# A change to a kernel

A Trainium2 kernel in Tile for eight cores. Each change is traced through the code before it is run; then its result is given, and at the end why.

## The inputs

From the reference program:

~~~python
kernel_name = 'mk_macaron_d1_jaxref_r4_4f53df'
~~~

The reference program's inputs, by name, type and shape, before any split over the cores:

~~~text
L0_attn_x: bfloat16 [8, 2048, 256]
L0_attn_Uq: bfloat16 [8, 32, 32]
L0_attn_Vq: bfloat16 [8, 32, 32]
L0_attn_bq: bfloat16 [8, 32]
L0_attn_Uk: bfloat16 [8, 32, 32]
L0_attn_Vk: bfloat16 [8, 32, 32]
L0_attn_bk: bfloat16 [8, 32]
L0_attn_Uv: bfloat16 [8, 32, 32]
L0_attn_Vv: bfloat16 [8, 32, 32]
L0_attn_bv: bfloat16 [8, 32]
L0_ffn_w_router: bfloat16 [256]
L0_ffn_W_qkv: bfloat16 [768, 256]
L0_ffn_W_out: bfloat16 [256, 256]
L0_ffn_g1: bfloat16 [256]
L0_ffn_g2: bfloat16 [256]
L0_ffn_W1: bfloat16 [682, 256]
L0_ffn_W2: bfloat16 [682, 256]
L0_ffn_W3: bfloat16 [256, 682]
~~~

## The kernel

This version passes the check below.

~~~python
import numpy as np
import concourse.bass as bass
import concourse.tile as tile
from concourse import mybir
BF = mybir.dt.bfloat16
F16 = mybir.dt.float16
F32 = mybir.dt.float32
I32 = mybir.dt.int32
ACT = mybir.ActivationFunctionType
ALU = mybir.AluOpType
AX = mybir.AxisListType
P = 128
T = 2048
D = 256
NT = 16
NX = 270
ALLC = ("core_a", "core_b", "hbm")
def input_shard_spec():
    return {"L0_attn_x": (ALLC, None, None)}
def kernel(tc, ins, outs):
    Kern(tc, ins, outs).run()
class Kern:
    def __init__(self, tc, ins, outs):
        self.tc, self.nc = tc, tc.nc
        self.ins = {k[3:]: v for k, v in ins.items()}
        self.out = outs[0]
    SHARED = {"f_P16": "g0", "rv15": "g0", "f_Pb": "g1", "rvf": "g1", "ub": "g4", "f_u": "g4", "wqkv": "g5", "AmT": "g5", "tk_j1": "g6", "f_q0p": "g6", "tk_j2": "g7", "f_q1p": "g7", "xn": "g2", "hn2": "g2", "xnT": "g3", "base": "g3", "raw": "rv"}
    def st(self, shape, dt, name, bufs=None):
        return self.sb.tile(shape, dt, name=name, tag=self.SHARED.get(name, name), bufs=bufs or 1)
    def pm(self, shape, dt=F32, name="pm"):
        return self.psm.tile(shape, dt, name=name, tag="m")
    def psc(self, shape, dt=F32):
        return self.pss.tile(shape, dt, name="sc", tag="sc")
    def copy(self, dst, src, act):
        if act:
            self.nc.scalar.activation(dst, src, ACT.Copy)
        else:
            self.nc.vector.tensor_copy(out=dst, in_=src)
    def rsqrt(self, y, v, shape, tag, steps=3):
        nc = self.nc
        t = self.st(shape, F32, "rs_t" + tag, bufs=2)
        ti = self.st(shape, I32, "rs_i" + tag, bufs=2)
        nc.vector.tensor_scalar(out=ti[:], in0=v.bitcast(I32), scalar1=1, scalar2=None, op0=ALU.logical_shift_right)
        nc.vector.tensor_scalar(out=y.bitcast(I32), in0=ti[:], scalar1=-1.0, scalar2=float(0x5F3759DF), op0=ALU.mult, op1=ALU.add)
        for _ in range(steps):
            nc.vector.scalar_tensor_tensor(out=t[:], in0=y, scalar=-0.5, in1=y, op0=ALU.mult, op1=ALU.mult)
            nc.vector.tensor_tensor(out=t[:], in0=t[:], in1=v, op=ALU.mult)
            nc.vector.scalar_tensor_tensor(out=y, in0=t[:], scalar=1.5, in1=y, op0=ALU.add, op1=ALU.mult)
    def split3(self, dst, src, shape, tag, n=3):
        nc = self.nc
        r = self.st(shape, F32, "sp" + tag, bufs=2)
        cur = src
        for i in range(n):
            nc.vector.tensor_copy(out=dst(i), in_=cur)
            if i < n - 1:
                nc.vector.tensor_tensor(out=r[:], in0=cur, in1=dst(i), op=ALU.subtract)
                cur = r[:]
    def run(self):
        tc, nc = self.tc, self.nc
        with (
            tc.tile_pool(name="sb", bufs=1) as self.sb,
            tc.psum_pool(name="psm", bufs=2) as self.psm,
            tc.psum_pool(name="pss", bufs=2) as self.pss,
            tc.psum_pool(name="psa", bufs=2) as self.psa,
        ):
            self.load()
            self.stats1()
            self.stream()
            self.ffn2()
    def load(self):
        tc, nc, st, ins = self.tc, self.nc, self.st, self.ins
        x = ins["attn_x"][0].rearrange("(p t) d -> p t d", p=P)
        self.xe = xe = st([P, NT, NX], BF, "xe")
        for i in range(4):
            (nc.sync if i % 2 == 0 else nc.scalar).dma_start(out=xe[:, 4 * i : 4 * i + 4, 0:D], in_=x[:, 4 * i : 4 * i + 4, :])
        i128 = np.eye(P, dtype=np.float32)
        tri = np.triu(np.ones((P, P), np.float32), 1)
        row = np.broadcast_to(np.arange(1, P + 1, dtype=np.float32), (P, P))
        pc = np.arange(P, dtype=np.float32)[:, None]
        blk = (np.arange(P)[:, None] // 32 == np.arange(4)[None, :]).astype(np.float32)
        ids = np.stack([np.broadcast_to(pc, (P, NT)), np.broadcast_to(np.arange(NT, dtype=np.float32), (P, NT))], 2).reshape(P, 32)
        dl = -(np.arange(P)[:, None] % 32 == np.arange(4)[None, :]).astype(np.float32)
        tbl = np.concatenate([i128, tri, row, pc, pc + 1, blk, ids, dl], 1).astype(np.float32)
        W = tbl.shape[1]
        dr = nc.inline_tensor(np.ascontiguousarray(tbl), name="ctab")
        self.ct = ct = st([P, W], F32, "ct")
        nc.sync.dma_start(out=ct[:], in_=dr[:, :])
        self.idf = ct[:, 0:P]
        self.cp, self.cp1 = ct[:, 384:385], ct[:, 385:386]
        blk4 = ct[:, 386:390]
        self.dl = ct[:, 422:426]
        self.wb = wb = st([P, D], BF, "wb")
        nc.scalar.dma_start(out=wb[:], in_=ins["ffn_w_router"][:].partition_broadcast(P))
        uv = st([P, 6, 2, 32], BF, "uv")
        for i, n in enumerate(("Uq", "Vq", "Uk", "Vk", "Uv", "Vv")):
            (nc.sync, nc.scalar)[i % 2].dma_start(out=uv[:, i], in_=ins["attn_" + n][:, :, :].rearrange("(c j) o r -> (j o) c r", c=2))
        bqk_b = st([P, 4], BF, "bqk_b")
        nc.sync.dma_start(out=bqk_b[:, 0:2], in_=ins["attn_bq"][:, :].rearrange("(c j) o -> (j o) c", c=2))
        nc.scalar.dma_start(out=bqk_b[:, 2:4], in_=ins["attn_bk"][:, :].rearrange("(c j) o -> (j o) c", c=2))
        self.bvb = bvb = st([P, D], BF, "bvb")
        nc.sync.dma_start(out=bvb[:], in_=ins["attn_bv"][:, :].rearrange("h o -> (h o)").partition_broadcast(P))
        gb = st([P, 4], BF, "gb")
        nc.sync.dma_start(out=gb[:, 0:2], in_=ins["ffn_g1"][:].rearrange("(c p) -> p c", p=P))
        nc.scalar.dma_start(out=gb[:, 2:4], in_=ins["ffn_g2"][:].rearrange("(c p) -> p c", p=P))
        wqkv = st([P, 6, D], BF, "wqkv")
        nc.sync.dma_start(out=wqkv[:], in_=ins["ffn_W_qkv"][:, :].rearrange("(c p) d -> p c d", p=P))
        wout = st([P, 2, D], BF, "wout")
        nc.scalar.dma_start(out=wout[:], in_=ins["ffn_W_out"][:, :].rearrange("(c p) d -> p c d", p=P))
        raw = st([P, 4608], BF, "raw")
        w12 = raw[:, 0:3072].rearrange("p (i c d) -> p i c d", i=2, c=6)
        nc.gpsimd.memset(w12[:, :, 5, :], 0.0)
        for i, n in enumerate(("ffn_W1", "ffn_W2")):
            nc.sync.dma_start(out=w12[:, i, 0:5], in_=ins[n][0:640, :].rearrange("(c p) d -> p c d", p=P))
            nc.scalar.dma_start(out=w12[0:42, i, 5], in_=ins[n][640:682, :])
        w3 = raw[:, 3072:4608].rearrange("p (c d) -> p c d", c=2)
        nc.gpsimd.memset(w3[:, :, 682:768], 0.0)
        nc.sync.dma_start(out=w3[:, :, 0:682], in_=ins["ffn_W3"][:, :].rearrange("(c p) d -> p c d", p=P))
        self.idb = st([P, P], BF, "idb")
        nc.vector.tensor_copy(out=self.idb[:], in_=self.idf)
        self.trib = st([P, P], BF, "trib")
        nc.vector.tensor_copy(out=self.trib[:], in_=ct[:, 128:256])
        self.rowb = st([P, P], BF, "rowb")
        nc.vector.tensor_copy(out=self.rowb[:], in_=ct[:, 256:384])
        self.onesb = st([P, P], BF, "onesb")
        nc.vector.memset(self.onesb[:], 1.0)
        self.ones16 = st([P, 16], F32, "ones16")
        nc.vector.memset(self.ones16[:], 1.0)
        nc.vector.tensor_copy(out=xe[:, :, 268:270], in_=ct[:, 390:422].rearrange("p (t two) -> p t two", two=2))
        self.bqk = st([P, 4], F32, "bqk")
        nc.vector.tensor_copy(out=self.bqk[:], in_=bqk_b[:])
        self.g = st([P, 4], F32, "g")
        nc.vector.tensor_copy(out=self.g[:], in_=gb[:])
        junk = st([P, D], F32, "junk", bufs=2)
        self.rc = rc = st([P, 2], F32, "rc")
        nc.vector.scalar_tensor_tensor(out=junk[:], in0=wb[:], scalar=1.0, in1=wb[:], op0=ALU.mult, op1=ALU.mult, accum_out=rc[:, 0:1])
        nc.vector.tensor_reduce(out=rc[:, 1:2], in_=wb[:], axis=AX.X, op=ALU.add)
        wn = st([P, 1], F32, "wn")
        wr = st([P, 1], F32, "wr")
        nc.vector.tensor_scalar(out=wn[:], in0=rc[:, 0:1], scalar1=1e-12, scalar2=None, op0=ALU.add)
        self.rsqrt(wr[:], wn[:], [P, 1], "w")
        bnd = st([P, 1], F32, "bnd")
        nc.vector.scalar_tensor_tensor(out=bnd[:], in0=wn[:], scalar=16.02, in1=wr[:], op0=ALU.mult, op1=ALU.mult)
        self.tw = tw = st([P, 5], F32, "tw")
        self.td = td = st([P, 4], F32, "td")
        for i in range(5):
            nc.vector.tensor_scalar(out=tw[:, i : i + 1], in0=bnd[:], scalar1=2.0 / 128 ** (i + 1), scalar2=None, op0=ALU.mult)
        for i in range(4):
            nc.vector.scalar_tensor_tensor(out=td[:, i : i + 1], in0=self.cp, scalar=tw[:, i + 1 : i + 2], in1=tw[:, i : i + 1], op0=ALU.mult, op1=ALU.subtract)
        self.lo0 = st([P, 1], F32, "lo0")
        nc.vector.tensor_scalar(out=self.lo0[:], in0=bnd[:], scalar1=-1.0, scalar2=None, op0=ALU.mult)
        self.thr0 = st([P, 1], F32, "thr0")
        nc.vector.scalar_tensor_tensor(out=self.thr0[:], in0=self.cp, scalar=tw[:, 0:1], in1=self.lo0[:], op0=ALU.mult, op1=ALU.add)
        ub = st([P, 6, 2, 4, 32], BF, "ub")
        for i in range(6):
            nc.gpsimd.tensor_tensor(
                out=ub[:, i], in0=uv[:, i].unsqueeze(2).to_broadcast([P, 2, 4, 32]),
                in1=blk4.unsqueeze(1).unsqueeze(3).to_broadcast([P, 2, 4, 32]), op=ALU.mult)
        self.wat = st([P, 3, 2, P], F16, "wat")
        for i in range(3):
            pt = self.pm([P, 2, P], BF)
            for c in range(2):
                nc.tensor.transpose(pt[:, c], ub[:, 2 * i, c].rearrange("p j r -> p (j r)"), self.idb[:])
            ut = st([P, 2, P], BF, "ut", bufs=2)
            nc.vector.tensor_copy(out=ut[:], in_=pt[:])
            pw = self.pm([P, 2, P])
            for c in range(2):
                nc.tensor.matmul(pw[:, c], ub[:, 2 * i + 1, c].rearrange("p j r -> p (j r)"), ut[:, c], start=True, stop=True)
            nc.vector.tensor_copy(out=self.wat[:, i], in_=pw[:])
        self.wqk = st([P, 2, 2, 16, 32], BF, "wqk")
        nc.gpsimd.memset(self.wqk[:], 0.0)
        self.wv = st([P, 2, D], BF, "wv")
        self.wo = st([P, 2, D], BF, "wo")
        self.w12t = st([P, 2, 2, 768], BF, "w12t")
        self.w3t = st([P, 6, D], BF, "w3t")
        k = 0
        def ev(dst, src, mul=None):
            nonlocal k
            k += 1
            if k % 2:
                nc.scalar.activation(dst, src, ACT.Copy, scale=mul or 1.0)
            elif mul:
                nc.vector.tensor_scalar(out=dst, in0=src, scalar1=mul, scalar2=None, op0=ALU.mult)
            else:
                nc.vector.tensor_copy(out=dst, in_=src)
        def tr(dst_src):
            pt = self.pm([P, 8, P], BF)
            for j, (_, s) in enumerate(dst_src):
                nc.tensor.transpose(pt[:, j], s, self.idb[:])
            return pt
        def ffn_weights():
            for i in range(2):
                yield
                pt = tr([(0, wqkv[:, 2 * i + oc, ic * P : ic * P + P]) for ic in range(2) for oc in range(2)])
                for ic in range(2):
                    ev(self.wqk[:, i, ic, :, 0:16], pt[:, 2 * ic : 2 * ic + 2].rearrange("p a (h e) -> p (a h) e", e=16))
            pt = tr([(0, wqkv[:, 4 + oc, ic * P : ic * P + P]) for ic in range(2) for oc in range(2)]
                    + [(0, wout[:, oc, ic * P : ic * P + P]) for ic in range(2) for oc in range(2)])
            ev(self.wv[:], pt[:, 0:4].rearrange("p (a b) e -> p a (b e)", a=2))
            ev(self.wo[:], pt[:, 4:8].rearrange("p (a b) e -> p a (b e)", a=2))
            yield
            for i in range(2):
                for ic in range(2):
                    pt = tr([(0, w12[:, i, oc, ic * P : ic * P + P]) for oc in range(6)])
                    ev(self.w12t[:, i, ic], pt[:, 0:6].rearrange("p a e -> p (a e)"))
                    yield
            for half in range(2):
                pt = tr([(0, w3[:, oc, (3 * half + j) * P : (3 * half + j) * P + P]) for j in range(3) for oc in range(2)])
                ev(self.w3t[:, 3 * half : 3 * half + 3], pt[:, 0:6].rearrange("p (a b) e -> p a (b e)", b=2), mul=0.5)
                yield
        self.ffn_weights = ffn_weights
    def row_stats(self, x, tiles, act_tiles, mv, dot, tag):
        nc, st = self.nc, self.st
        s12 = st([P, NT, 2], F32, "s12" + tag)
        nx0 = st([P, NT], F32, "nx0" + tag)
        for t in act_tiles:
            nc.gpsimd.tensor_scalar(out=nx0[:, t : t + 1], in0=x(t)[:, 0:1], scalar1=-1.0, scalar2=None, op0=ALU.mult)
        for t in tiles:
            xr = x(t)
            if t in act_tiles:
                for i, f in enumerate((ACT.Identity, ACT.Square)):
                    ja = st([P, D], F32, "junka", bufs=2)
                    nc.scalar.activation(ja[:], xr, f, bias=nx0[:, t : t + 1], accum_out=s12[:, t, i : i + 1])
            else:
                bs = st([P, 6], F32, "bs", bufs=4)
                nc.vector.bn_stats(out=bs[:], in_=xr)
                nc.vector.bn_aggr(out=mv[:, t, :], in_=bs[:])
            junk = st([P, D], F32, "junk", bufs=2)
            nc.vector.scalar_tensor_tensor(out=junk[:], in0=xr, scalar=1.0, in1=self.wb[:], op0=ALU.mult, op1=ALU.mult, accum_out=dot[:, t : t + 1])
        if act_tiles:
            a0, a1 = act_tiles[0], act_tiles[-1] + 1
            step = act_tiles[1] - act_tiles[0]
            sl = slice(a0, a1, step)
            nc.vector.tensor_scalar(out=s12[:, sl, 0], in0=s12[:, sl, 0], scalar1=1.0 / D, scalar2=None, op0=ALU.mult)
            nc.vector.tensor_tensor(out=mv[:, sl, 0], in0=s12[:, sl, 0], in1=nx0[:, sl], op=ALU.subtract)
            nc.vector.tensor_tensor(out=mv[:, sl, 1], in0=s12[:, sl, 0], in1=s12[:, sl, 0], op=ALU.mult)
            nc.vector.scalar_tensor_tensor(out=mv[:, sl, 1], in0=s12[:, sl, 1], scalar=1.0 / D, in1=mv[:, sl, 1], op0=ALU.mult, op1=ALU.subtract)
    def ln_score(self, q4, mv, dot, n, tag):
        nc, st = self.nc, self.st
        ve = st([P, n], F32, "lf_ve" + tag, bufs=2)
        m, r, s = (q4[:, i, :] for i in (0, 1, 3))
        nc.vector.tensor_scalar(out=ve[:], in0=mv[:, :, 1], scalar1=1e-5, scalar2=None, op0=ALU.add)
        u = st([P, n], F32, "lf_u" + tag, bufs=2)
        nc.vector.scalar_tensor_tensor(out=u[:], in0=mv[:, :, 0], scalar=self.rc[:, 1:2], in1=dot[:], op0=ALU.mult, op1=ALU.subtract)
        self.rsqrt(r, ve[:], [P, n], tag)
        nc.vector.scalar_tensor_tensor(out=s, in0=u[:], scalar=-1.0, in1=r, op0=ALU.mult, op1=ALU.mult)
        nc.vector.tensor_copy(out=m, in_=mv[:, :, 0])
    def ln_rms(self, q4, mv, n, tag):
        nc, st = self.nc, self.st
        r, rh = q4[:, 1, :], q4[:, 2, :]
        u = st([P, n], F32, "lf_u" + tag, bufs=2)
        w = st([P, n], F32, "lf_w" + tag, bufs=2)
        nc.vector.tensor_tensor(out=w[:], in0=r, in1=r, op=ALU.mult)
        nc.vector.tensor_tensor(out=w[:], in0=w[:], in1=mv[:, :, 1], op=ALU.mult)
        nc.vector.tensor_scalar(out=w[:], in0=w[:], scalar1=1e-6, scalar2=None, op0=ALU.add)
        self.rsqrt(u[:], w[:], [P, n], tag)
        nc.vector.tensor_tensor(out=rh, in0=u[:], in1=r, op=ALU.mult)
    def stats1(self):
        nc, st = self.nc, self.st
        mv = st([P, NT, 2], F32, "mv")
        dot = st([P, NT], F32, "dot")
        self.row_stats(lambda t: self.xe[:, t, 0:D], range(NT), list(range(1, NT, 2)), mv, dot, "A")
        self.q4 = q4 = st([P, 4, NT], F32, "q4")
        self.ln_score(q4, mv, dot, NT, "A")
        a = st([P, NT], F32, "a1")
        v1 = st([P, NT], F32, "v1")
        c = st([P, NT], F32, "c1")
        nc.vector.tensor_scalar(out=a[:], in0=q4[:, 1, :], scalar1=0.5, scalar2=1.0, op0=ALU.mult, op1=ALU.add)
        nc.vector.tensor_tensor(out=v1[:], in0=a[:], in1=a[:], op=ALU.mult)
        nc.vector.tensor_tensor(out=v1[:], in0=v1[:], in1=mv[:, :, 1], op=ALU.mult)
        nc.vector.tensor_scalar(out=v1[:], in0=v1[:], scalar1=1e-5, scalar2=None, op0=ALU.add)
        self.rsqrt(c[:], v1[:], [P, NT], "A")
        nc.vector.tensor_tensor(out=c[:], in0=c[:], in1=a[:], op=ALU.mult)
        self.xn = xn = st([P, NT, D], F16, "xn")
        nmc = st([P, NT], F32, "nmc")
        nc.vector.scalar_tensor_tensor(out=nmc[:], in0=q4[:, 0, :], scalar=-1.0, in1=c[:], op0=ALU.mult, op1=ALU.mult)
        def norm(t):
            if t in (3, 4, 5, 6, 7):
                nc.scalar.activation(xn[:, t], self.xe[:, t, 0:D], ACT.Identity, scale=c[:, t : t + 1], bias=nmc[:, t : t + 1])
            else:
                e = nc.vector if t in (15, 0, 1, 2) else nc.gpsimd
                e.tensor_scalar(out=xn[:, t], in0=self.xe[:, t, 0:D], scalar1=q4[:, 0, t : t + 1], scalar2=c[:, t : t + 1], op0=ALU.subtract, op1=ALU.mult)
        self.norm = norm
        self.mv = mv
    def topk(self, s, background=None):
        nc, st = self.nc, self.st
        sa = [self.psc([P, 8, P]) for _ in range(2)]
        for t in range(NT):
            nc.tensor.matmul(sa[t // 8][:, t % 8], s[:, t : t + 1].to_broadcast([P, P]), self.idf, start=True, stop=True)
        if background:
            background()
        tw, td = self.tw, self.td
        lo, thr = self.lo0, self.thr0
        for it in range(4):
            j1 = st([P, 1024], BF, "tk_j1")
            j2 = st([P, 1024], BF, "tk_j2")
            c1 = st([P, 1], F32, "tk_c1", bufs=2)
            c2 = st([P, 1], F32, "tk_c2", bufs=2)
            nc.scalar.activation(j2[:], sa[1][:].rearrange("p a b -> p (a b)"), ACT.Sign, scale=-1.0, bias=thr[:], accum_out=c2[:])
            nc.vector.tensor_scalar(out=j1[:], in0=sa[0][:].rearrange("p a b -> p (a b)"), scalar1=thr[:], scalar2=None, op0=ALU.is_gt, op1=ALU.add, accum_out=c1[:])
            kc = st([P, 1], F32, "tk_kc", bufs=2)
            nc.vector.tensor_scalar(out=kc[:], in0=c1[:], scalar1=-1.0, scalar2=128.0 - 512.0, op0=ALU.mult, op1=ALU.add)
            ind = st([P, 1], BF, "tk_ind", bufs=2)
            nc.vector.scalar_tensor_tensor(out=ind[:], in0=c2[:], scalar=-0.5, in1=kc[:], op0=ALU.mult, op1=ALU.is_ge)
            pn = self.pm([P, 1])
            nc.tensor.matmul(pn[:], self.onesb[:], ind[:], start=True, stop=True)
            l1 = st([P, 1], F32, "tk_l1", bufs=2)
            nc.vector.scalar_tensor_tensor(out=l1[:], in0=tw[:, it : it + 1], scalar=-1.0 if it < 3 else -4.0, in1=lo[:], op0=ALU.mult, op1=ALU.add)
            ci = st([P, 1], F32, "tk_ci", bufs=2)
            nc.vector.tensor_tensor(out=ci[:], in0=lo[:], in1=td[:, it : it + 1], op=ALU.add)
            if it < 3:
                thr = st([P, 1], F32, "tk_thr", bufs=2)
                nc.vector.scalar_tensor_tensor(out=thr[:], in0=pn[:], scalar=tw[:, it : it + 1], in1=ci[:], op0=ALU.mult, op1=ALU.add)
            lo = st([P, 1], F32, "tk_lo", bufs=2)
            nc.vector.scalar_tensor_tensor(out=lo[:], in0=pn[:], scalar=tw[:, it : it + 1], in1=l1[:], op0=ALU.mult, op1=ALU.add)
        m = st([P, NT], BF, "tk_m", bufs=2)
        nc.vector.tensor_scalar(out=m[:], in0=s, scalar1=lo[:], scalar2=None, op0=ALU.is_gt)
        return m
    def scan(self, m, n):
        nc, st = self.nc, self.st
        sc = st([P, NT], BF, "px_s", bufs=2)
        nc.vector.tensor_tensor_scan(out=sc[:, 0:n], data0=self.ones16[:, 0:n], data1=m[:, 0:n], initial=0.0, op0=ALU.mult, op1=ALU.add)
        return sc
    def onehot(self, slot, name, eng):
        sel = self.st([P, NT, P], BF, name)
        for t in range(NT):
            eng[t % len(eng)].tensor_scalar(out=sel[:, t], in0=self.rowb[:], scalar1=slot[:, t : t + 1], scalar2=None, op0=ALU.is_equal)
        return sel
    def select1(self):
        nc, st = self.nc, self.st
        m = self.topk(self.q4[:, 3, :], lambda: [self.norm(t) for t in [15] + list(range(15))])
        sc = self.scan(m, 15)
        pp = self.pm([P, 3])
        nc.tensor.matmul(pp[:, 0:1], self.trib[:], sc[:, 14:15], start=True, stop=True)
        nc.tensor.matmul(pp[:, 1:2], self.trib[:], m[:, 15:16], start=True, stop=True)
        nc.tensor.matmul(pp[:, 2:3], self.onesb[:], sc[:, 14:15], start=True, stop=True)
        pf = st([P, 3], F32, "s1_pf")
        nc.vector.tensor_copy(out=pf[:], in_=pp[:])
        slot = st([P, NT], F32, "slot")
        slb = st([P, NT], BF, "slb")
        nc.vector.tensor_scalar(out=slot[:, 0:15], in0=sc[:, 0:15], scalar1=pf[:, 0:1], scalar2=None, op0=ALU.add)
        nc.vector.tensor_scalar(out=slot[:, 15:16], in0=pf[:, 1:2], scalar1=pf[:, 2:3], scalar2=1.0, op0=ALU.add, op1=ALU.add)
        mf = st([P, NT], F32, "mf")
        nc.vector.scalar_tensor_tensor(out=mf[:], in0=slot[:], scalar=128.5, in1=m[:], op0=ALU.is_lt, op1=ALU.mult)
        nc.vector.tensor_tensor(out=slb[:], in0=slot[:], in1=mf[:], op=ALU.mult)
        um = st([P, NT], F32, "um")
        nc.vector.tensor_scalar(out=um[:], in0=mf[:], scalar1=-1.0, scalar2=1.0, op0=ALU.mult, op1=ALU.add)
        self.rk = rk = st([P, 1], F32, "rk15")
        nc.vector.tensor_tensor(out=rk[:], in0=self.cp1, in1=pf[:, 1:2], op=ALU.subtract)
        nc.vector.tensor_scalar(out=rk[:], in0=rk[:], scalar1=um[:, 15:16], scalar2=mf[:, 15:16], op0=ALU.mult, op1=ALU.subtract)
        self.slot = slot
        nc.vector.tensor_tensor(out=slot[:], in0=slot[:], in1=mf[:], op=ALU.mult)
        self.slb, self.um = slb, um
        self.Am = st([P, 15, P], BF, "Am")
        self.Dm = st([P, 15, P], BF, "Dm")
        self.xnT = st([P, 2, T], F16, "xnT")
        self.QT = st([P, 2, T], F16, "QT")
        self.KT = st([P, 2, T], F16, "KT")
        self.V = st([P, NT, 8, 33], F16, "V")
        nc.gpsimd.memset(self.V[:, :, :, 32:33], 1.0)
    def perm_block(self, b):
        nc = self.nc
        n = min(4, 15 - 4 * b)
        (nc.gpsimd if b else nc.vector).tensor_tensor(
            out=self.Dm[:, 4 * b : 4 * b + n], in0=self.idb[:].unsqueeze(1).to_broadcast([P, n, P]),
            in1=self.um[:, 4 * b : 4 * b + n].unsqueeze(2).to_broadcast([P, n, P]), op=ALU.mult)
        pb = self.pm([P, 4, P])
        for j in range(n):
            nc.tensor.matmul(pb[:, j], self.slb[:, 4 * b + j : 4 * b + j + 1].to_broadcast([P, P]), self.idb[:], start=True, stop=True)
        nc.vector.tensor_scalar(out=self.Am[:, 4 * b : 4 * b + n], in0=pb[:, 0:n], scalar1=self.rk[:], scalar2=None, op0=ALU.is_equal)
    def permute(self, b, c, act):
        nc = self.nc
        n = min(4, 15 - 4 * b)
        pt = self.pm([P, 4, P])
        cs = slice(c * P, c * P + P)
        nc.tensor.matmul(pt[:, 0:n], self.xn[:, 15, cs], self.Am[:, 4 * b : 4 * b + n], start=True, stop=False, skip_group_check=True)
        for j in range(n):
            nc.tensor.matmul(pt[:, j], self.xn[:, 4 * b + j, cs], self.Dm[:, 4 * b + j], start=False, stop=j == n - 1, skip_group_check=True)
        self.copy(self.xnT[:, c, 512 * b : 512 * b + n * P].rearrange("p (a e) -> p a e", e=P), pt[:, 0:n], act)
    def proj_qk(self, i, c, s0, s1, act):
        nc = self.nc
        dst = (self.QT, self.KT)[i]
        pq = self.pm([P, 512])
        nc.tensor.matmul(pq[:, 0 : s1 - s0], self.wat[:, i, c], self.xnT[:, c, s0:s1], start=True, stop=True)
        b = self.bqk[:, 2 * i + c : 2 * i + c + 1]
        if act:
            nc.scalar.activation(dst[:, c, s0:s1], pq[:, 0 : s1 - s0], ACT.Identity, bias=b)
        else:
            nc.vector.tensor_scalar(out=dst[:, c, s0:s1], in0=pq[:, 0 : s1 - s0], scalar1=b, scalar2=None, op0=ALU.add)
    def proj_v(self, c, t0, n, act):
        nc = self.nc
        pv = self.pm([P, 4, P])
        for j in range(n):
            t = t0 + j
            nc.tensor.matmul(pv[:, j], self.xnT[:, c, t * P : t * P + P], self.wat[:, 2, c], start=True, stop=True)
        self.copy(self.V[:, t0 : t0 + n, 4 * c : 4 * c + 4, 0:32], pv[:, 0:n].rearrange("p t (h e) -> p t h e", e=32), act)
    def stream(self):
        nc, st = self.nc, self.st
        self.mv2 = st([P, NT, 2], F32, "mv2")
        self.dot2 = st([P, NT], F32, "dot2")
        self.q42 = st([P, 4, NT], F32, "q42")
        self.xe2 = st([P, NT, NX], F16, "xe2")
        self.x2 = st([P, NT, D], F32, "x2")
        self.tid = st([P, NT], F32, "tid")
        self.part = {}
        self.acc = {}
        self.pend = []
        self.select1()
        first = [(0, 0), (0, 1), (1, 0), (1, 1), (0, 2), (0, 3), (1, 2), (1, 3)] + [(2, hp) for hp in range(4)]
        rest = [(3, hp) for hp in range(4)]
        lead = [(0, 0, kt) for kt in range(15)]
        units = [(qb, hp, kt) for qb, hp in first[1:] for kt in range(15)]
        late = [(qb, hp, 15) for qb, hp in sorted(first)] + [(qb, hp, kt) for qb, hp in rest for kt in range(NT)]
        for b in range(4):
            n = min(4, 15 - 4 * b)
            self.perm_block(b)
            self.permute(b, 0, False)
            self.proj_qk(1, 0, 512 * b, 512 * b + n * P, b == 0)
            if b == 0:
                self.proj_qk(0, 0, 0, 512, False)
            self.proj_v(0, 4 * b, n, False)
            for u in lead[4 * b : 4 * b + 4]:
                self.unit(u)
        side = self.side_early()
        for i, u in enumerate(units):
            self.unit(u)
            next(side, None)
        for _ in side:
            pass
        side = self.side_late()
        for u in late:
            self.unit(u)
            next(side, None)
        for _ in side:
            pass
        self.unit(None)
    def unit(self, u):
        nc, st = self.nc, self.st
        if u:
            qb, hp, kt = u
            ps = self.psc([P, 2, 512])
            for hh in range(2):
                h = 2 * hp + hh
                rg = slice(32 * (h % 4), 32 * (h % 4) + 32)
                nc.tensor.matmul(ps[:, hh], self.KT[rg, h // 4, kt * P : kt * P + P], self.QT[rg, h // 4, qb * 512 : qb * 512 + 512], start=True, stop=True)
            pt = st([P, 2, 512], BF, "pt", bufs=4)
            exp = nc.scalar.activation(pt[:], ps[:], ACT.Exp, scale=float(1.0 / np.sqrt(32.0)))
            self.pend.append((u, pt))
        while len(self.pend) > (2 if u else 0):
            (qb, hp, kt), pt = self.pend.pop(0)
            early = qb < 3
            first = kt == 0 or (early and kt == 15)
            last = kt == 15 or (early and kt == 14)
            if first:
                self.acc[qb, hp] = self.psa.tile([P, 2, 4, 33], F32, name="acc", tag="acc")
            a = self.acc[qb, hp]
            for hh in range(2):
                for q in range(4):
                    nc.tensor.matmul(a[:, hh, q], pt[:, hh, q * P : q * P + P], self.V[:, kt, 2 * hp + hh], start=first and hh == 0 and q == 0, stop=last, skip_group_check=True)
            if last and kt == 14:
                pa = self.part[qb, hp] = st([P, 2, 4, 33], F32, "part%d%d" % (qb, hp))
                nc.vector.tensor_copy(out=pa[:], in_=a[:])
            elif last:
                self.finish_pair(qb, hp, a)
    def finish_pair(self, qb, hp, a):
        nc, st = self.nc, self.st
        v = a
        if (qb, hp) in self.part:
            v = self.part[qb, hp]
            nc.vector.tensor_tensor(out=v[:], in0=a[:], in1=v[:], op=ALU.add)
        v = v[:].rearrange("p h q e -> p q h e")
        rc = st([P, 4, 2], F32, "oa_rc", bufs=2)
        nc.vector.reciprocal(out=rc[:], in_=v[:, :, :, 32])
        on = st([P, 4, 2, 32], F32, "oa_n", bufs=2)
        nc.vector.tensor_tensor(out=on[:], in0=v[:, :, :, 0:32], in1=rc[:].unsqueeze(3).to_broadcast([P, 4, 2, 32]), op=ALU.mult)
        dst = self.x2[:, 4 * qb : 4 * qb + 4, 64 * hp : 64 * hp + 64]
        nc.vector.tensor_tensor(out=dst, in0=dst, in1=on[:].rearrange("p j h e -> p j (h e)"), op=ALU.add)
        if hp == 3:
            self.finish_block(qb)
    def side_early(self):
        nc, st = self.nc, self.st
        self.proj_qk(0, 0, 512, 1024, False)
        yield
        for b in range(4):
            n = min(4, 15 - 4 * b)
            self.permute(b, 1, False)
            yield
            self.proj_qk(1, 1, 512 * b, 512 * b + n * P, False)
            yield
            if b < 2:
                self.proj_qk(0, 1, 512 * b, 512 * b + 512, False)
                yield
            self.proj_v(1, 4 * b, n, False)
            yield
        q4 = self.q4
        self.ln_rms(q4, self.mv, NT, "A")
        self.split3(lambda i: self.xe[:, :, 256 + 4 * i : 260 + 4 * i].rearrange("p t q -> p q t"), q4[:], [P, 4, NT], "A")
        yield
        self.sel = self.onehot(self.slot, "sel", [nc.gpsimd])
        yield
        yield from self.ffn1()
        for c in range(2):
            for b in (2, 3):
                self.proj_qk(0, c, 512 * b, 512 * b + 512, False)
                yield
        for t in range(8):
            self.residual(t)
            yield
    def side_late(self):
        nc, st = self.nc, self.st
        for t in range(8, 15):
            self.residual(t)
            yield
        pr = self.pm([P, P])
        nc.tensor.matmul(pr[:], self.rk[:].to_broadcast([P, P]), self.idf, start=True, stop=True)
        rkb = st([P, P], BF, "rkb")
        nc.vector.tensor_copy(out=rkb[:], in_=pr[:])
        yield
        self.AmT = st([P, 15, P], BF, "AmT")
        for t in range(15):
            nc.gpsimd.tensor_scalar(out=self.AmT[:, t], in0=rkb[:], scalar1=self.slot[:, t : t + 1], scalar2=None, op0=ALU.is_equal)
            yield
    def gather(self, sel, xe, ncol):
        nc = self.nc
        pg = self.pm([P, ncol])
        for t in range(NT):
            nc.tensor.matmul(pg[:], sel[:, t], xe[:, t, 0:ncol], start=t == 0, stop=t == NT - 1)
        return pg
    def two(self, dst, src, prec, scale=None):
        nc = self.nc
        if prec:
            if scale is None:
                nc.vector.tensor_copy(out=dst[:, 0], in_=src)
                nc.vector.tensor_tensor(out=dst[:, 1], in0=src, in1=dst[:, 0], op=ALU.subtract)
            else:
                nc.vector.tensor_scalar(out=dst[:, 0], in0=src, scalar1=scale, scalar2=None, op0=ALU.mult)
                nc.vector.scalar_tensor_tensor(out=dst[:, 1], in0=src, scalar=scale, in1=dst[:, 0], op0=ALU.mult, op1=ALU.subtract)
        else:
            nc.scalar.activation(dst[:, 0], src, ACT.Copy, scale=scale if scale is not None else 1.0)
    def trans2(self, src, prec, scales):
        nc, st = self.nc, self.st
        dst = st([P, 2, 2, P], BF, "tr2", bufs=2)
        pt = self.pm([P, 2, P], F32 if prec else BF)
        for c in range(2):
            nc.tensor.transpose(pt[:, c], src[:, c * P : c * P + P], self.idf if prec else self.idb[:])
        if scales is None:
            self.two(dst[:].rearrange("p h c s -> p h (c s)"), pt[:].rearrange("p c s -> p (c s)"), prec)
        else:
            for c in range(2):
                self.two(dst[:, :, c], pt[:, c], prec, scales[c])
        return dst
    def rows(self, pg):
        nc, st = self.nc, self.st
        xg = st([P, NX], F32, "xg")
        nc.vector.tensor_copy(out=xg[:], in_=pg[:])
        qs = st([P, 4], F32, "qs")
        nc.vector.tensor_reduce(out=qs[:], in_=xg[:, 256:268].rearrange("p (i q) -> p q i", q=4), axis=AX.X, op=ALU.add)
        xs = st([P, D], F32, "f_xs")
        nc.vector.tensor_scalar(out=xs[:], in0=xg[:, 0:D], scalar1=qs[:, 0:1], scalar2=qs[:, 1:2], op0=ALU.subtract, op1=ALU.mult)
        return xg, qs, xs
    def ffn(self, xs, hT, s, prec):
        nc, st = self.nc, self.st
        hl = (0, 1) if prec else (0,)
        dt, idn = (F32, self.idf) if prec else (BF, self.idb[:])
        tg = "p" if prec else "b"
        pb = self.pm([P, P])
        nc.tensor.matmul(pb[:], s.to_broadcast([P, P]), self.idf, start=True, stop=True)
        mk = st([P, 2, P], BF, "f_mk")
        nc.vector.tensor_scalar(out=mk[:, 0], in0=pb[:], scalar1=s, scalar2=-30000.0, op0=ALU.is_lt, op1=ALU.mult)
        nc.vector.tensor_scalar(out=mk[:, 1], in0=pb[:], scalar1=s, scalar2=-30000.0, op0=ALU.is_gt, op1=ALU.mult)
        yield
        qk = []
        ops = [(ic, h) for h in hl for ic in range(2)]
        for i in range(2):
            pq = self.pm([P, 4, P])
            for oc in range(4):
                for n, (ic, h) in enumerate(ops):
                    nc.tensor.matmul(pq[:, oc], self.wqk[:, i, ic].rearrange("p a e -> p (a e)")[:, oc * P : oc * P + P], hT[:, h, ic], start=n == 0, stop=n == len(ops) - 1)
            q = st([P, 4, P], dt, "f_q%d%s" % (i, tg))
            if i == 0:
                nc.vector.tensor_scalar(out=q[:], in0=pq[:], scalar1=0.25, scalar2=None, op0=ALU.mult)
            else:
                self.copy(q[:], pq[:], not prec)
            qk.append(q)
            yield
        qT, kT = qk
        pv = self.pm([P, D])
        for n, (ic, h) in enumerate(ops):
            nc.tensor.matmul(pv[:], hT[:, h, ic], self.wv[:, ic], start=n == 0, stop=n == len(ops) - 1)
        if prec:
            v17 = st([P, 2, 16, 17], F16, "f_v16")
            nc.gpsimd.memset(v17[:, 0, :, 16:17], 1.0)
            nc.gpsimd.memset(v17[:, 1, :, 16:17], 0.0)
            src = pv[:].rearrange("p (h e) -> p h e", e=16)
            nc.vector.tensor_copy(out=v17[:, 0, :, 0:16], in_=src)
            nc.vector.tensor_tensor(out=v17[:, 1, :, 0:16], in0=src, in1=v17[:, 0, :, 0:16], op=ALU.subtract)
        else:
            v17 = st([P, 1, 16, 17], BF, "f_vb")
            nc.gpsimd.memset(v17[:, 0, :, 16:17], 1.0)
            nc.scalar.activation(v17[:, 0, :, 0:16], pv[:].rearrange("p (h e) -> p h e", e=16), ACT.Copy)
        yield
        def scores(j0, which, extra):
            if prec:
                ps = [self.pm([P, 4, P]) for _ in range(2)]
            else:
                t = self.psc([P, 2, 4, P])
                ps = [t[:, 0], t[:, 1]]
            rgs = [slice(32 * (j0 + i), 32 * (j0 + i) + 32) for i in range(2)]
            for i in range(2):
                nc.tensor.matmul(ps[i][:] if prec else ps[i], self.idb[:], mk[:, which].unsqueeze(1).to_broadcast([P, 4, P]), start=True, stop=False, skip_group_check=True)
            if extra is not None:
                for i in range(2):
                    nc.tensor.matmul(ps[i][:] if prec else ps[i], self.onesb[rgs[i], :], extra[rgs[i]], start=False, stop=False, skip_group_check=True)
            a, b = (qT, kT) if which == 0 else (kT, qT)
            for c in range(4):
                for i in range(2):
                    nc.tensor.matmul(ps[i][:, c], a[rgs[i], c], b[rgs[i], c], start=False, stop=c == 3, skip_group_check=True)
            return ps if prec else t
        mx = st([P, 4, 32], BF, "f_mx")
        nc.gpsimd.memset(mx[:], 0.0)
        for j0 in (0, 2):
            ps = scores(j0, 0, None)
            if prec:
                for i in range(2):
                    nc.vector.tensor_reduce(out=mx[:, j0 + i, 0:4], in_=ps[i][:], axis=AX.X, op=ALU.max)
            else:
                nc.vector.tensor_reduce(out=mx[:, j0 : j0 + 2, 0:4], in_=ps[:], axis=AX.X, op=ALU.max)
            yield
        pmx = self.pm([P, P], BF)
        nc.tensor.transpose(pmx[:], mx[:].rearrange("p j c -> p (j c)"), self.idb[:])
        mT = st([P, 4, P], BF, "f_mT")
        nc.vector.tensor_tensor(out=mT[:], in0=pmx[:].unsqueeze(1).to_broadcast([P, 4, P]), in1=self.dl.unsqueeze(2).to_broadcast([P, 4, P]), op=ALU.mult)
        yield
        PT = st([P, 2, 4, 4, P], F16, "f_P16") if prec else st([P, 1, 4, 4, P], BF, "f_Pb")
        for j0 in (0, 2):
            ps = scores(j0, 1, mT)
            if prec:
                for i in range(2):
                    pf32 = st([P, 4, P], F32, "f_P32", bufs=2)
                    nc.scalar.activation(pf32[:], ps[i][:], ACT.Exp)
                    nc.vector.tensor_copy(out=PT[:, 0, j0 + i], in_=pf32[:])
                    nc.vector.tensor_tensor(out=PT[:, 1, j0 + i], in0=pf32[:], in1=PT[:, 0, j0 + i], op=ALU.subtract)
            else:
                nc.scalar.activation(PT[:, 0, j0 : j0 + 2], ps[:], ACT.Exp)
            yield
        po = self.pm([P, 16, 17])
        pairs = [(0, 0), (0, 1), (1, 0)] if prec else [(0, 0)]
        for h in range(16):
            for n, (a, b) in enumerate(pairs):
                nc.tensor.matmul(po[:, h], PT[:, a, h % 4, h // 4], v17[:, b, h], start=n == 0, stop=n == len(pairs) - 1)
        rcp = st([P, 16], F32, "f_rc")
        nc.vector.reciprocal(out=rcp[:], in_=po[:, :, 16])
        o = st([P, 16, 16], dt, "f_o" + tg)
        nc.vector.tensor_tensor(out=o[:], in0=po[:, :, 0:16], in1=rcp[:].unsqueeze(2).to_broadcast([P, 16, 16]), op=ALU.mult)
        yield
        oT = self.trans2(o[:].rearrange("p h e -> p (h e)"), prec, None)
        pa = self.pm([P, D])
        for n, (ic, h) in enumerate(ops):
            nc.tensor.matmul(pa[:], oT[:, h, ic], self.wo[:, ic], start=n == 0, stop=n == len(ops) - 1)
        self.y = y = st([P, D], F32, "f_y")
        nc.vector.tensor_tensor(out=y[:], in0=pa[:], in1=xs, op=ALU.add)
        yield
        junk = st([P, D], F32, "junk", bufs=2)
        ss = st([P, 2], F32, "f_ss")
        nc.vector.scalar_tensor_tensor(out=junk[:], in0=y[:], scalar=1.0 / D, in1=y[:], op0=ALU.mult, op1=ALU.mult, accum_out=ss[:, 0:1])
        nc.vector.tensor_scalar(out=ss[:, 0:1], in0=ss[:, 0:1], scalar1=1e-6, scalar2=None, op0=ALU.add)
        self.rsqrt(ss[:, 1:2], ss[:, 0:1], [P, 1], "f", 3 if prec else 2)
        yield
        h2 = st([P, D], dt, "f_h2" + tg)
        nc.vector.tensor_scalar(out=h2[:], in0=y[:], scalar1=ss[:, 1:2], scalar2=None, op0=ALU.mult)
        hT = self.trans2(h2[:], prec, [self.g[:, 2 + c : 3 + c] for c in range(2)])
        yield
        u = st([P, 2, 6, P], BF, "f_u")
        for k in range(2):
            oc0, oc1 = 3 * k, 3 * k + 3
            ab = []
            for i in range(2):
                pab = self.pm([P, 3, P])
                for oc in range(oc0, oc1):
                    for n, (ic, h) in enumerate(ops):
                        nc.tensor.matmul(pab[:, oc - oc0], self.w12t[:, i, ic, oc * P : oc * P + P], hT[:, h, ic], start=n == 0, stop=n == len(ops) - 1)
                ab.append(pab)
            yield
            th = st([P, 3, P], F32, "f_th", bufs=2)
            nc.scalar.activation(th[:], ab[0][:], ACT.Tanh, scale=0.5)
            nc.vector.scalar_tensor_tensor(out=th[:], in0=th[:], scalar=1.0, in1=ab[0][:], op0=ALU.add, op1=ALU.mult)
            if prec:
                nc.vector.tensor_tensor(out=th[:], in0=th[:], in1=ab[1][:], op=ALU.mult)
                nc.gpsimd.tensor_copy(out=u[:, 0, oc0:oc1], in_=th[:])
                nc.gpsimd.tensor_tensor(out=u[:, 1, oc0:oc1], in0=th[:], in1=u[:, 0, oc0:oc1], op=ALU.subtract)
            else:
                nc.vector.tensor_tensor(out=u[:, 0, oc0:oc1], in0=th[:], in1=ab[1][:], op=ALU.mult)
            yield
        pf = self.pm([P, D])
        ops = [(oc, h) for oc in range(6) for h in hl]
        for n, (oc, h) in enumerate(ops):
            nc.tensor.matmul(pf[:], u[:, h, oc], self.w3t[:, oc], start=n == 0, stop=n == len(ops) - 1)
        nc.vector.tensor_tensor(out=y[:], in0=pf[:], in1=y[:], op=ALU.add)
        yield
    def ffn1(self):
        nc, st = self.nc, self.st
        yield from self.ffn_weights()
        pg = self.gather(self.sel, self.xe, NX)
        xg, qs, xs = self.rows(pg)
        yield
        h0 = st([P, D], F32, "f_h0")
        nc.vector.tensor_scalar(out=h0[:], in0=xg[:, 0:D], scalar1=qs[:, 0:1], scalar2=qs[:, 2:3], op0=ALU.subtract, op1=ALU.mult)
        hT = self.trans2(h0[:], True, [self.g[:, c : c + 1] for c in range(2)])
        yield
        yield from self.ffn(xs[:], hT, qs[:, 3:4], True)
        y = self.y
        x1 = self.x2[:, 15, :]
        nc.vector.scalar_tensor_tensor(out=x1, in0=y[:], scalar=0.5, in1=xg[:, 0:D], op0=ALU.mult, op1=ALU.add)
        nc.vector.scalar_tensor_tensor(out=self.tid[:, 15:16], in0=xg[:, 268:269], scalar=16.0, in1=xg[:, 269:270], op0=ALU.mult, op1=ALU.add)
        bs = st([P, 6], F32, "bs", bufs=4)
        mv = st([P, 2], F32, "mvs")
        nc.vector.bn_stats(out=bs[:], in_=x1)
        nc.vector.bn_aggr(out=mv[:], in_=bs[:])
        rr = st([P, 1], F32, "rrs")
        nc.vector.tensor_scalar(out=mv[:, 1:2], in0=mv[:, 1:2], scalar1=1e-5, scalar2=None, op0=ALU.add)
        self.rsqrt(rr[:], mv[:, 1:2], [P, 1], "f")
        xl = st([P, D], F16, "xl")
        nc.vector.tensor_scalar(out=xl[:], in0=x1, scalar1=mv[:, 0:1], scalar2=rr[:], op0=ALU.subtract, op1=ALU.mult)
        yield
        pt = self.pm([P, 2, P])
        idh = st([P, P], F16, "idh")
        nc.vector.tensor_copy(out=idh[:], in_=self.idf)
        for c in range(2):
            nc.tensor.matmul(pt[:, c], xl[:, c * P : c * P + P], idh[:], start=True, stop=True)
        nc.vector.tensor_copy(out=self.xnT[:, :, 1920:2048], in_=pt[:])
        nc.vector.tensor_tensor(out=x1, in0=x1, in1=self.bvb[:], op=ALU.add)
        yield
        for c in range(2):
            for i in (1, 0):
                self.proj_qk(i, c, 1920, 2048, False)
            self.proj_v(c, 15, 1, False)
            yield
    def residual(self, t):
        nc, st = self.nc, self.st
        pg = self.pm([P, NX])
        nc.tensor.matmul(pg[:], self.Dm[:, t], self.xe[:, t], start=True, stop=False)
        nc.tensor.matmul(pg[:], self.Am[:, t], self.xe[:, 15], start=False, stop=True)
        st8 = st([P, 16], F32, "r_st", bufs=2)
        nc.vector.tensor_reduce(out=st8[:, 0:4], in_=pg[:, 256:268].rearrange("p (i q) -> p q i", q=4), axis=AX.X, op=ALU.add)
        nc.vector.tensor_scalar(out=st8[:, 4:5], in0=st8[:, 1:2], scalar1=0.5, scalar2=1.0, op0=ALU.mult, op1=ALU.add)
        nc.vector.scalar_tensor_tensor(out=st8[:, 5:6], in0=st8[:, 0:1], scalar=-0.5, in1=st8[:, 1:2], op0=ALU.mult, op1=ALU.mult)
        nc.vector.tensor_scalar(out=self.x2[:, t], in0=pg[:, 0:D], scalar1=st8[:, 4:5], scalar2=st8[:, 5:6], op0=ALU.mult, op1=ALU.add)
        nc.vector.tensor_scalar(out=st8[:, 6:7], in0=pg[:, 268:269], scalar1=16.0, scalar2=None, op0=ALU.mult)
        nc.vector.tensor_tensor(out=self.tid[:, t : t + 1], in0=st8[:, 6:7], in1=pg[:, 269:270], op=ALU.add)
        nc.gpsimd.tensor_tensor(out=self.x2[:, t], in0=self.x2[:, t], in1=self.bvb[:], op=ALU.add)
    def finish_block(self, qb):
        nc, st = self.nc, self.st
        ts = slice(4 * qb, 4 * qb + 4)
        tail = qb == 3
        if qb == 0:
            self.hn2 = st([P, NT, D], BF, "hn2")
            self.base = st([P, NT, D], BF, "base")
        self.row_stats(lambda t: self.x2[:, t], range(4 * qb, 4 * qb + 4), [13, 15] if tail else [], self.mv2, self.dot2, "B")
        q, mv = self.q42[:, :, ts], self.mv2[:, ts]
        self.ln_score(q, mv, self.dot2[:, ts], 4, "B")
        if tail:
            self.m2 = self.topk(self.q42[:, 3, :])
        self.ln_rms(q, mv, 4, "B")
        for t in range(4 * qb, 4 * qb + 4):
            nc.gpsimd.tensor_scalar(out=self.hn2[:, t], in0=self.x2[:, t], scalar1=self.q42[:, 0, t : t + 1], scalar2=self.q42[:, 2, t : t + 1], op0=ALU.subtract, op1=ALU.mult)
        self.split3(lambda i: self.xe2[:, ts, 256 + 4 * i : 260 + 4 * i].rearrange("p t q -> p q t"), q, [P, 4, 4], "B")
        ii = st([P, 3, 4], I32, "fb_i", bufs=2)
        nc.vector.tensor_copy(out=ii[:, 0], in_=self.tid[:, ts])
        nc.vector.tensor_scalar(out=ii[:, 1], in0=ii[:, 0], scalar1=4, scalar2=None, op0=ALU.logical_shift_right)
        nc.vector.tensor_scalar(out=ii[:, 2], in0=ii[:, 0], scalar1=15, scalar2=None, op0=ALU.bitwise_and)
        nc.vector.tensor_copy(out=self.xe2[:, ts, 268:270].rearrange("p t q -> p q t"), in_=ii[:, 1:3])
        ab = st([P, 2, 4], F32, "fb_ab", bufs=2)
        nc.vector.tensor_scalar(out=ab[:, 0], in0=q[:, 1], scalar1=0.5, scalar2=1.0, op0=ALU.mult, op1=ALU.add)
        nc.vector.scalar_tensor_tensor(out=ab[:, 1], in0=q[:, 0], scalar=-0.5, in1=q[:, 1], op0=ALU.mult, op1=ALU.mult)
        for j in range(4):
            t = 4 * qb + j
            nc.gpsimd.tensor_copy(out=self.xe2[:, t, 0:D], in_=self.x2[:, t])
            nc.vector.tensor_scalar(out=self.base[:, t], in0=self.x2[:, t], scalar1=ab[:, 0, j : j + 1], scalar2=ab[:, 1, j : j + 1], op0=ALU.mult, op1=ALU.add)
        n = 3 if tail else 4
        rv = self.exchange(self.base[:, 4 * qb : 4 * qb + n], [P, n, D], "rv")
        o = self.out[:, :, :].rearrange("r (p t) d -> p r t d", p=P)
        nc.sync.dma_start(out=o[:, :, 4 * qb : 4 * qb + n, :], in_=rv[:])
    def exchange(self, src, shape, tag):
        tc = self.tc
        rv = self.st([P, 8] + list(shape[1:]), BF, tag)
        with tc.collective(replica_groups=[list(range(8))], shared_outs=[rv[:]], sems=1) as cc:
            (sem,) = cc.sems
            inc = cc.remote_dma_broadcast_einops(rv[:], src, remote_sem=sem, repeat="R p n f -> S p R n f")
            cc.wait_inc(sem, inc, acquire=[rv[:]])
        return rv
    def scatter(self, rv, j, tag):
        tc, nc, st = self.tc, self.nc, self.st
        ids = st([P, 8], I32, tag + "_id")
        for r in range(8):
            nc.vector.tensor_scalar(out=ids[:, r : r + 1], in0=rv[:, r, j, 256:258].bitcast(I32), scalar1=float(T * r), scalar2=None, op0=ALU.add)
        flat = self.out[:, :, :].rearrange("b t d -> (b t) d")
        for r in range(8):
            d = nc.gpsimd.indirect_dma_start(
                out=flat, out_offset=bass.IndirectOffsetOnAxis(ap=ids[:, r : r + 1], axis=0),
                in_=rv[:, r, j, 0:D], in_offset=None)
            d = d.ins if hasattr(d, "ins") else d.inst
            tc.declare_no_dep(d, group=tag, reason="the cores' rows are disjoint")
            tc.add_to_no_dep_group(tag, d)
    def ffn2(self):
        nc, st = self.nc, self.st
        m = self.m2
        sc = self.scan(m, 16)
        pp = self.pm([P, 1])
        nc.tensor.matmul(pp[:], self.trib[:], sc[:, 15:16], start=True, stop=True)
        slot = st([P, NT], F32, "slot2")
        nc.vector.scalar_tensor_tensor(out=slot[:], in0=sc[:], scalar=pp[:, 0:1], in1=m[:], op0=ALU.add, op1=ALU.mult)
        sel = self.onehot(slot, "sel", [nc.vector])
        ph = self.pm([P, 2, P])
        for c in range(2):
            for t in range(NT):
                nc.tensor.matmul(ph[:, c], self.hn2[:, t, c * P : c * P + P], sel[:, t], start=t == 0, stop=t == NT - 1)
        hT = st([P, 2, 2, P], BF, "tr2", bufs=2)
        for c in range(2):
            nc.scalar.activation(hT[:, 0, c], ph[:, c], ACT.Copy, scale=self.g[:, c : c + 1])
        pg = self.gather(sel, self.xe2, NX)
        xg, qs, xs = self.rows(pg)
        for _ in self.ffn(xs[:], hT, qs[:, 3:4], False):
            pass
        y = self.y
        fin = st([P, 1, 258], BF, "fin")
        tf = st([P, 1], F32, "tf")
        nc.vector.scalar_tensor_tensor(out=tf[:], in0=xg[:, 268:269], scalar=16.0, in1=xg[:, 269:270], op0=ALU.mult, op1=ALU.add)
        nc.vector.tensor_copy(out=fin[:, 0, 256:258].bitcast(I32), in_=tf[:])
        nc.vector.scalar_tensor_tensor(out=fin[:, 0, 0:D], in0=y[:], scalar=0.5, in1=xg[:, 0:D], op0=ALU.mult, op1=ALU.add)
        r15 = st([P, 2, 258], BF, "r15")
        p15 = self.pm([P, D])
        for t in range(15):
            nc.tensor.matmul(p15[:], self.AmT[:, t], self.base[:, t], start=t == 0, stop=t == 14)
        nc.scalar.activation(r15[:, 0, 0:D], p15[:], ACT.Copy)
        nc.gpsimd.memset(r15[:, 0, 256:258], 0.0)
        nc.gpsimd.tensor_copy(out=r15[:, 1, 0:D], in_=self.base[:, 15])
        nc.vector.tensor_copy(out=r15[:, 1, 256:258].bitcast(I32), in_=self.tid[:, 15:16])
        rv = self.exchange(r15[:], [P, 2, 258], "rv15")
        o = self.out[:, :, :].rearrange("r (p t) d -> p r t d", p=P)
        nc.sync.dma_start(out=o[:, :, 15, :], in_=rv[:, :, 0, 0:D])
        self.scatter(rv, 1, "s15")
        rf = self.exchange(fin[:], [P, 1, 258], "rvf")
        self.scatter(rf, 0, "fin")
~~~

## The check

Each version is built for the chip and then run in the instruction-level simulator with its race detector on. The run must end, and the outputs must be finite and agree with the reference within bounds. A version can fail by a data race, a semaphore race, a deadlock, NaN or inf, wrong values, a read of memory that it has not written, or a refusal by the build. The simulator fills memory that was never written with NaN and refuses most reads of bytes that still belong to an earlier tile. Tile gives a tile its slot at its first write; tiles of one tag take their slots in the order in which the code first writes them, while other ready work may be reordered; a deadlock over slots is found when the kernel is built. The race detector takes semaphore waits and drains, with what follows from them, as order. Queue order serves between TensorE's matmuls and transposes, except in the row-tile case below; on another engine it does not order a compute instruction's write after an earlier compute instruction's read, whatever the distance. It also counts as data races, when nothing orders them, two engines on one PSUM bank and 32-partition quadrant, reads included; two matmuls from different row tiles of one tiling mode into one bank and quadrant; and two Pool instructions in which different Q7 cores both read or both write the same 16 partitions, the cores being counted from each operand's start partition. A wait on an engine's compute instruction covers its earlier compute instructions. Most reads of SBUF or PSUM bytes last written under another tensor's name are refused, padding included.

## Change 1, to the kernel above

~~~diff
--- before.py
+++ after.py
@@ -421,9 +421,12 @@
             for u in lead[4 * b : 4 * b + 4]:
                 self.unit(u)
         side = self.side_early()
+        n = 0
         for i, u in enumerate(units):
             self.unit(u)
-            next(side, None)
+            n -= 1
+            if n <= 0:
+                n = next(side, 1000)
         for _ in side:
             pass
         side = self.side_late()
@@ -479,32 +482,33 @@
     def side_early(self):
         nc, st = self.nc, self.st
         self.proj_qk(0, 0, 512, 1024, False)
-        yield
+        yield 1
         for b in range(4):
             n = min(4, 15 - 4 * b)
             self.permute(b, 1, False)
-            yield
+            yield 1
             self.proj_qk(1, 1, 512 * b, 512 * b + n * P, False)
-            yield
+            yield 1
             if b < 2:
                 self.proj_qk(0, 1, 512 * b, 512 * b + 512, False)
-                yield
+                yield 1
             self.proj_v(1, 4 * b, n, False)
-            yield
+            yield 1
+        for c in range(2):
+            for b in (2, 3):
+                self.proj_qk(0, c, 512 * b, min(512 * b + 512, 1920), False)
+                yield 1
         q4 = self.q4
         self.ln_rms(q4, self.mv, NT, "A")
         self.split3(lambda i: self.xe[:, :, 256 + 4 * i : 260 + 4 * i].rearrange("p t q -> p q t"), q4[:], [P, 4, NT], "A")
-        yield
+        yield 1
         self.sel = self.onehot(self.slot, "sel", [nc.gpsimd])
-        yield
-        yield from self.ffn1()
-        for c in range(2):
-            for b in (2, 3):
-                self.proj_qk(0, c, 512 * b, 512 * b + 512, False)
-                yield
+        yield 1
+        for _ in self.ffn1():
+            yield 3
         for t in range(8):
             self.residual(t)
-            yield
+            yield 1
     def side_late(self):
         nc, st = self.nc, self.st
         for t in range(8, 15):
~~~

### Trace

1. The diff by hunk.
 - Hunk 1, `stream`: a counter `n` starts at 0. After each unit it drops by one, and when it is at or below zero `n = next(side, 1000)` advances the side generator. No buffer is named.
 - Hunk 2, `side_early`: each `yield` becomes `yield 1`. The four `proj_qk(0, c, 512 * b, ...)` calls for b in (2, 3) move from behind `ffn1` to before `ln_rms`, and their end column is clipped to `min(512 * b + 512, 1920)`. `yield from self.ffn1()` becomes a loop that yields 3. Touched: QT columns 1024 to 1919, reads of xnT, the `m` tag of `psm`, and the place of every side step among the units.

2. Does the counter run as meant, with only numbers in it? Unit 0 takes n from 0 to -1, and `next` returns 1. Unit 1 makes it 0, and `next` runs again. A value of 1 therefore means one step per unit. After a yield of 3, n goes 2, 1, 0, so the next step comes on the third unit. `side_early` now yields an integer at every point: all its own yields are `yield 1`, and the values of `ffn1` are discarded by `for _ in self.ffn1(): yield 3`. No None can reach `n -= 1`. `side_late` still yields None, but its loop ignores the value.

3. Does the reuse of the name `n` hurt? The lead loop sets `n = min(4, 15 - 4 * b)` and has finished before `n = 0`. `side_early` has its own local `n`, set again at each b. The later loop of `stream` reads no `n`.

4. How many units does the side work span? The first projection is 1 step. The blocks give 4 + 4 + 3 + 3 = 14, the moved projections 4, then ln_rms and sel 2: 21 steps. In `ffn1`, `ffn_weights` yields 2 + 1 + 4 + 2 = 9. The rows and h0 yields add 2. `ffn` yields 1 (mk) + 2 (qk) + 1 (v) + 2 (mx) + 1 (mT) + 2 (PT) + 1 (o) + 1 (y) + 1 (ss) + 1 (h2) + 4 (u) + 1 = 18, and the tail yields 1 + 1 + 2 = 4. That is 33, about 99 units. With 8 residuals the sum is 21 + 99 + 8 = 128. `units` holds 11 pairs times 15 = 165, so the side ends inside the loop. Had it not, `for _ in side: pass` would drain it before `side_late`. On exhaustion n becomes 1000, more than the units left.

5. Is every operand of a unit written in code before the unit reads it? Unit 0 is (0, 1, 0): QT columns 0 to 511 with c = 0, written in the lead loop. Unit 15 is (1, 0, 0): QT 512 to 1023, written by step 0 after unit 0. Unit 45 is (0, 2, 0): h // 4 = 1, so it needs QT, KT and V of c = 1. The 14 steps that make them run after units 1 to 14. Unit 105 is (2, 0, 0): QT 1024 to 1535 with c = 0. The moved projections run after units 15 to 18. Unit 135, (2, 2, 0), needs the same with c = 1, also from those four steps. The slower pace cannot starve these reads, because the projections no longer sit behind `ffn1`.

6. Do the moved projections read written xnT? For b = 2 they read 1024 to 1535, written by `permute(2, c)` with n = 4. For b = 3 the end is min(2048, 1920) = 1920, so 1536 to 1919 is read. `permute(3, c)` has n = 15 - 12 = 3 and writes `512 * b : 512 * b + n * P` = 1536 to 1919. That is exact. c = 0 was permuted in the lead loop and c = 1 in the four blocks just before. Without the clip, columns 1920 to 2047 would have been read before `ffn1` wrote them; the clip closes this.

7. Then who writes QT 1920 to 2047? `ffn1` ends with `for i in (1, 0): self.proj_qk(i, c, 1920, 2048, False)` for both c, after the copy into `self.xnT[:, :, 1920:2048]`. Here i = 0 is QT. Only qb = 3 reads these columns (1536 to 2047), and `rest` runs in `late`, after the side is drained. The removed projection wrote the same bytes with the same weights and bias, so losing that second write changes no value.

8. Other late data: the kt = 15 units need KT, and V[:, 15], from the end of `ffn1`. Both lie in `late`. `finish_pair` for early blocks fires at kt = 15, in `late`; x2 tiles 0 to 7 come from residuals before it. For qb = 2 the first finish is late unit 8, popped two units later. Residuals 8 to 11 ran after late units 0 to 3.

9. Shapes and PSUM: the b = 3 call uses `pq[:, 0:384]` of a [128, 512] fp32 tile, 1536 bytes in one bank, start and stop in one matmul. VectorE reads PSUM with an SBUF bias and writes F16 to SBUF, which is legal. The PSUM total is unchanged: m 2 banks, sc 4, acc 2.

10. Can the stretched pacing lock a slot cycle? `ab` holds both `m` slots over a yield, and now up to three units come between. These units use sc, acc, pt and part, never `m`. Tanh and the multiplies release the pair before the next `pm`. The moved projections each take one `m` slot and free it by their own evacuation. acc takes a third tile only after the first has been copied into `part`. No tile waits on a later one of its tag.

11. Shared tags: xnT shares g3 with base. The moved reads come earlier, and base is first written in `finish_block`, in `late`. hn2 over xn is likewise late. The g4 to g7 users keep their order, since `ffn1` and `select1` keep theirs.

12. Races: score matmuls from different row groups go to `ps[:, 0]` and `ps[:, 1]`, one 2 KiB bank each, and a reused sc slot waits for its Exp. The moved matmuls take all 128 rows into an `m` bank of their own. The semaphores for QT writes against unit reads come from Tile's access tracking in code order, which steps 5 to 7 show to be write before read.

13. Weighing: no fault was found. The riskiest new access is the early read of xnT for b = 3. `min(512 * b + 512, 1920)` closes it, with `proj_qk(i, c, 1920, 2048, False)` filling the remaining QT columns. The change looks like a rebalancing of side work, and the forecast is a pass.

Verdict before the run: it passes the check (chance of passing: 93 in 100).

### Result

The version passed the check.

## Why change 1 passed

A near version read memory that it had not written, or went out of bounds:

~~~text
concourse.bass_interp.WorkerFailure: Worker process crashed during simulation: 1 (exit code 1), 2 (exit code 1), 3 (exit code 1), 4 (exit code 1), 5 (exit code 1), 6 (exit code 1), 7 (exit code 1), 8 (exit code 1)
Worker 1 raised RuntimeError: Attempt to read data for sbuf tensor QT_527 (id: 156) accessed memory that's uninitialized
(The other workers' errors are in this exception's `raised`, and on stderr.)
~~~

From that version to this one:

~~~diff
--- before.py
+++ after.py
@@ -495,4 +495,8 @@
             self.proj_v(1, 4 * b, n, False)
             yield 1
+        for c in range(2):
+            for b in (2, 3):
+                self.proj_qk(0, c, 512 * b, min(512 * b + 512, 1920), False)
+                yield 1
         q4 = self.q4
         self.ln_rms(q4, self.mv, NT, "A")
@@ -503,8 +507,4 @@
         for _ in self.ffn1():
             yield 3
-        for c in range(2):
-            for b in (2, 3):
-                self.proj_qk(0, c, 512 * b, 512 * b + 512, False)
-                yield 1
         for t in range(8):
             self.residual(t)
~~~

The place most likely to break is unit 105, (2, 0, 0). It is the first unit whose score matmul reads QT from column 1024: `self.QT[rg, h // 4, qb * 512 : qb * 512 + 512]` with qb = 2.

The order in which the code traces writes and reads decides the case. Tile can make a read wait only for a write already traced. This rests on the code and on the near version's message, an uninitialized read of `QT_527`.

In the near version the projections stand behind `ffn1`, whose 33 yields now each last three units. The 17 side steps before it run after units 0 to 16. The `ffn1` steps run after units 17, 20, up to 113, so the first projection of QT 1024 would come after unit 116. Unit 105 then reads bytes that nothing has written. The message names only QT, so this unit is the likely reader.

In the passing version the moved call `self.proj_qk(0, c, 512 * b, min(512 * b + 512, 1920), False)` runs after units 15 to 18. The `min` also keeps it off xnT columns 1920 to 2047, which `ffn1` writes later; omitting that clip was not run. `ffn1` itself projects those last columns. Before the change, one step per unit put the projections after units 50 to 53, still ahead of unit 105.

On a chip. No chip run of this version is shown, and a pass in the simulator leaves that open.

The trace in hindsight. Step 5 decided it, placing unit 105 against the projections after units 15 to 18 and noting that they "no longer sit behind `ffn1`". Steps 6 and 7 closed the clipped end and the last 128 columns. Recounted: 21 side steps before `ffn1`, 33 yields in it taking 99 units, 8 residuals, 128 of 165 units. Step 1 overstates one thing: the first 15 side steps keep their places, after units 0 to 14, so not every side step moves. The pass settles the slot doubt of step 10 for the build, and the order of the QT and xnT accesses in the simulator. No step rested on left-out lines.

To carry over. When a side generator is slowed or reordered against a unit loop, compute for each tile range the unit that first reads it and the unit after which its write is issued, and check that moved producers read only columns already written.
